# A change to a kernel

A Trainium2 kernel in raw Bass. Each change is traced through the code before it is run; then its result is given, and at the end why.

## The inputs

From the reference program:

~~~python
kernel_name = 'mk_audio_tower_d1_tok_audfeat2048_r4_5f5965'
~~~

The reference program's inputs, by name, type and shape:

~~~text
x: float32 [64, 250, 64]
L0_tok_W: float32 [1024, 512]
L0_tok_b: float32 [512]
L0_tok_g1: float32 [1024]
L0_tok_b1: float32 [1024]
L0_tok_g2: float32 [512]
L0_tok_b2: float32 [512]
L0_attn_Wq: float32 [512, 512]
L0_attn_Wk: float32 [512, 512]
L0_attn_Wv: float32 [512, 512]
L0_attn_Wo: float32 [512, 512]
L0_attn_gamma: float32 [32]
L0_attn_beta: float32 [32]
L0_ffn_gate_w: float32 [64, 512]
L0_ffn_w_gate: float32 [64, 512, 352]
L0_ffn_w_up: float32 [64, 512, 352]
L0_ffn_w_down: float32 [64, 352, 512]
L0_ffn_sw_gate: float32 [512, 704]
L0_ffn_sw_up: float32 [512, 704]
L0_ffn_sw_down: float32 [704, 512]
~~~

## The kernel

This version passes the check below. Parts that the changes do not touch are left out, as marked.

~~~python
from contextlib import ExitStack
import concourse.bass as bass
from concourse import mybir
ALU = mybir.AluOpType
ACT = mybir.ActivationFunctionType
AX = mybir.AxisListType
F32 = mybir.dt.float32
F16 = mybir.dt.float16
U32 = mybir.dt.uint32
P = 128
SEQ = 15
TILE = 8 * SEQ
EPS_TOK, EPS = 1e-6, 1e-5
TOP = 6
CAP = 64
BANK = 512
def build(nc, x, x_cols, w_tok, b_tok, gb1, g2, b2, wq_t, wk_t, wv_t, wo_t, gamma, beta, gate_t,
          w_gate, w_up, w_down, w_rest, sw_gate, sw_up, sw_down, out):
    TOK, IN = x.shape
    HID = w_tok.shape[1]
    TILES = TOK // TILE
    KI, KH = IN // P, HID // P
    D = gamma.shape[0]
    HEADS = HID // D
    E, _, I = w_gate.shape
    IC = [(c * P, min(P, I - c * P)) for c in range(-(-I // P))]
# ... lines 27 to 29 left out
    EPAIRS = E // 2
    ROUND = 4
    ROUNDS = EPAIRS // ROUND
    SH = SI // 2
# ... lines 34 to 37 left out
    with ctx:
# ... lines 39 to 41 left out
        def sem(name, first=0):
            s = ctx.enter_context(nc.semaphore(name))
            start[name] = first
            return s
        def done(eng, s, n, each=1):
            eng.wait_ge(s, (n + 1) * each + start[s.name])
        def reusable(eng, s, n, depth):
            assert start[s.name] >= depth
            eng.wait_ge(s, n + 1 + start[s.name] - depth)
        def held(eng, s, value, carrier):
            eng.wait_ge(s, value)
            eng.sem_inc(carrier, 1)
        bank = [ctx.enter_context(nc.psum_tensor(f"bank{i}", [P, BANK], F32)) for i in range(8)]
# ... lines 55 to 58 left out
        H = h_mem[0:TILE, 0:TILES * HID].rearrange("p (t n) -> p t n", t=TILES)
        X2T = sb("X2T", [P, KH, TOK])
        logits = sb("logits", [TILE, TILES, E])
        ident = sb("ident", [P, P])
        FULL = I // P
# ... lines 64 to 70 left out
        RING = 2 * GU + WD
        ring0 = sb("ring0", [P, RING])
        WORDS = KI * HID + 4 * KH * HID
        wmem = sb("wmem", [P, WORDS])
        wt = wmem[:, 0:KI * HID].rearrange("p (c n) -> p c n", c=KI)
        def attn_w(i):
            a = KI * HID + i * KH * HID
            return wmem[:, a:a + KH * HID].rearrange("p (c n) -> p c n", c=KH)
        wq, wk, wv, wo = (attn_w(i) for i in range(4))
        assert KH * SI <= KI * HID and KH * SI + 2 * len(HC) * HID <= 3 * KH * HID
        swg = wmem[:, 0:KH * SI].rearrange("p (c n) -> p c n", c=KH)
        swu = wmem[:, KI * HID:KI * HID + KH * SI].rearrange("p (c n) -> p c n", c=KH)
        swd = wmem[:, KI * HID + KH * SI:KI * HID + KH * SI + 2 * len(HC) * HID]\
            .rearrange("p (c n) -> p c n", c=2 * len(HC))
        gt = sb("gt", [P, KH, E])
        ring1 = sb("ring1", [P, RING])
        work_words = {0: 0, 2: 0}
        WORK = 11712
        work = sb("work", [P, WORK])
        def carve(part, words):
            a = work_words[part]
            work_words[part] += words
            assert work_words[part] <= WORK, (part, work_words)
            return work[:, a:a + words]
        xT = carve(0, KI * TILE).rearrange("p (c q) -> p c q", c=KI)
        xin = carve(0, IN).rearrange("p (c q) -> p c q", c=KI)
        a_n = carve(0, HID).rearrange("p (c q) -> p c q", c=KH)
        aT = carve(0, KH * TILE).rearrange("p (c q) -> p c q", c=KH)
        kT = carve(0, KH * TILE).rearrange("p (c q) -> p c q", c=KH)
        qT = carve(0, KH * TILE).rearrange("p (c q) -> p c q", c=KH)
# ... lines 101 to 108 stand in the diff
        vv = carve(0, HID)
# ... lines 110 to 116 stand in the diff
        s_row = h_mem[0:TILE, TILES * HID:TILES * HID + HID]
        slots = carve(0, TOP * CAP // 2).bitcast(F16).rearrange("p (k s) -> p k s", k=TOP)
        chosen = carve(0, TOP * E // 2).bitcast(F16).rearrange("p (k e) -> p k e", k=TOP)
        placed = carve(0, TOP * E).rearrange("p (k e) -> p k e", k=TOP)
        x2 = carve(0, HID).rearrange("p (c q) -> p c q", c=KH)
        zeros = ring1[:, RING - 2 * HID:RING]
        s_x = carve(2, KH * TILE).rearrange("p (c q) -> p c q", c=KH)
        s_a = carve(2, SI).rearrange("p (a n) -> p a n", a=2)
        s_hT = carve(2, 2 * len(HC) * TILE).rearrange("p (c q) -> p c q", q=TILE)
        s_y = carve(2, HID)
        assert work_words[2] <= KI * TILE + IN + HID
        work_words[2] = KI * TILE + IN + HID
        xgT = [carve(2, KH * P).rearrange("p (c q) -> p c q", c=KH) for _ in range(2)]
# ... lines 130 to 133 left out
        wo_at = KI * HID + 3 * KH * HID
        sw_end = KH * SI
        assert 2 * FULL * HID <= KH * HID and sw_end + 2 * HID <= KI * HID
        third = slot_of(h_mem[:, 0:GU], h_mem[:, GU:2 * GU], wmem[:, wo_at:wo_at + 2 * FULL * HID],
                        wmem[:, sw_end:sw_end + 2 * HID])
        wslot = [ring_slot(ring0), ring_slot(ring1), third]
# ... lines 140 to 145 left out
        gb = sb("gb", [P, KI, 2])
# ... lines 147 to 152 left out
        rs = sb("rs", [TILE, 4])
# ... lines 154 to 162 left out
        chosen_place = sb("chosen_place", [TILE, TOP])
        mask = sb("mask", [TILE, E], F16)
        before = sb("before", [TILE, E], F16)
        upper = sb("upper", [TILE, TILE], F16)
        ones_b = sb("ones_b", [TILE, TILE], F16)
        token_no = sb("token_no", [TILE, 1])
        empty_row = sb("empty_row", [P, 1])
        out_half = sb("out_half", [P, 1])
        rowsum = sb("rowsum", [TILE, TILES])
        token = sb("token", [P, EPAIRS])
        row_f = sb("row_f", [P, EPAIRS])
        row_in = sb("row_in", [P, EPAIRS], U32)
        row_out = sb("row_out", [P, EPAIRS], U32)
# ... lines 176 to 182 stand in the diff
        rows_mm = sem("rows_mm")
        w_fold = sem("w_fold")
        row_ok = sem("row_ok")
        w_qk_in = [sem(f"w_qk_in{i}") for i in range(2)]
        w_v_in = sem("w_v_in")
        gam_in = sem("gam_in")
        qk_fold = [sem(f"qk_fold{i}") for i in range(2)]
        bet_ok = sem("bet_ok")
        w_o_in = sem("w_o_in")
        small_in = sem("small_in")
        rows_in = sem("rows_in")
        x_first_in = [sem(f"x_first_in{i}") for i in range(3)]
        xT_first_in = [sem(f"xT_first_in{i}") for i in range(2)]
        x_in = sem("x_in")
        carry_p = sem("carry_p")
# ... lines 198 to 201 left out
        h_mm = sem("h_mm", 1)
        h_add = sem("h_add", 1)
# ... lines 204 to 276 left out
        def tile_rows(a, t, c):
            return a[bass.ds(t * TILE, TILE), :].rearrange("t (c q) -> t c q", c=c)
        def columns_of_x(t):
            return x_cols[bass.ds(t * P, P), :].rearrange("p (c q) -> p c q", c=KI)
        gamma_row = gamma.rearrange("(a d) -> a d", a=1)
        beta_row = beta.rearrange("(a d) -> a d", a=1)
        def piece(sp, i, k, pair):
            if k < 2:
                of = (w_gate, w_up)[k][2 * pair:2 * pair + 2].rearrange("e (p c) i -> p e (c i)", p=P)
                to = wslot[i][k].rearrange("p (e n) -> p e n", e=2)
            else:
                n = P if k == 2 else I - FULL * P
                of, to = (w_down, w_rest)[k - 2][pair * n:pair * n + n, :], wslot[i][k][0:n]
            sp.dma_start(to, of).then_inc(w_in[i][k], 16)
# ... lines 291 to 296 left out
            return v[0:TILE, :].rearrange("p (h d) -> p h d", d=D)
        def bcast_head(r):
            return r[:, :].unsqueeze(1).to_broadcast([TILE, HEADS, D])
        def per_head(s):
            return s.unsqueeze(2).to_broadcast([TILE, 2 * HEADS, D])
        RT_MASK, RT_PLACE, RT_ONE_HOT, RT_STEPS = 8, 9, 12, 13
        RT_CHOICE = 3
        def place_bank(t):
            return bank[2] if isinstance(t, int) and t + 4 >= TILES else bank[0]
        def list_bank(t):
            return bank[4] if isinstance(t, int) and t + 3 >= TILES else bank[7]
        LISTED = 3
        ZEROED = 16 * (2 + ALL // (2 * P))
# ... lines 310 to 334 stand in the diff
            sp.dma_start(gt[:, :, :], gate_t.rearrange("(p c) n -> p c n", p=P)).then_inc(w_o_in, 16)
            load_pair(sp, 0, 0)
            def dense_turn(t, columns, rows):
                if columns:
                    done(sp, h_mm, t + 2)
                    sp.dma_start(xT, columns_of_x(t + 3)).then_inc(xT_in, 16)
                if rows:
                    done(sp, x_mv, t + 3)
                    sp.dma_start(xin[0:TILE], tile_rows(x, t + 4, KI)).then_inc(x_in, 16)
                done(sp, r_add, t)
                sp.dma_start(out[bass.ds(t * TILE, TILE), :].rearrange("t (a n) -> t a n", a=1),
                             H[:, bass.ds(t, 1), :]).then_inc(h_out, 16)
# ... lines 347 to 351 left out
            done(sp, h_mm, 1)
            load_pair(sp, 1, 1)
            with sp.Fori(1, TILES - 4) as t:
                dense_turn(t, True, True)
            dense_turn(TILES - 4, True, False)
            done(sp, h_mm, TILES - 1)
# ... lines 358 to 402 left out
        def _(pool):
            def pool_done(s, n):
                if isinstance(n, int):
                    return done(pool, s, n)
                held(pool, s, n + 1 + start[s.name], carry_p)
            for s in (added_all, s_added):
                pool.sem_inc(s, start[s.name])
            nc.gpsimd.memset(ident[:, :], 0.0)
# ... lines 411 to 413 left out
            nc.gpsimd.affine_select(out=ident[:, :], in_=ident[:, :], compare_op=ALU.not_equal, fill=1.0,
# ... lines 415 to 423 left out
                pool.wait_ge(consts, 4 + n)
            nc.gpsimd.iota(expert_no[:, :], pattern=[[1, E]], base=0, channel_multiplier=0,
                           allow_small_or_imprecise_dtypes=True)
            nc.gpsimd.iota(token_no[:, :], pattern=[[0, 1]], base=1, channel_multiplier=1,
                           allow_small_or_imprecise_dtypes=True)
            nc.gpsimd.iota(empty_row[:, :], pattern=[[0, 1]], base=TOK + 1, channel_multiplier=1,
                           allow_small_or_imprecise_dtypes=True)
            nc.gpsimd.memset(before[:, :], 0.0)
            nc.gpsimd.memset(token[:, :], 0.0).then_inc(consts, 1)
            def mask_scores(t):
                for g in range(KH):
                    pool_done(s_sq, t * KH + g)
# ... lines 436 to 441 stand in the diff
            pool.dma_start(table[TOK:ALL, :], zeros[0:CAP, 0:ROW]).then_inc(zero_out, 16)
# ... lines 443 to 449 stand in the diff
                nc.gpsimd.indirect_dma_start(
                    out=xg[q], out_offset=None, in_=table,
                    in_offset=bass.IndirectOffsetOnAxis(ap=list_in[:, q:q + 1], axis=0),
                    bounds_check=ALL - 1, oob_is_err=True).then_inc(xg_in[q], 16)
            def gather_again(q, pair):
                pool_done(xg_tp, pair - ROUND)
                pool_done(w_cp, pair - ROUND)
                gather(q, pair)
            def add_shared(t, pairs):
                pool_done(sy_ev, t)
                pool.dma_start(out[bass.ds(t * TILE, TILE), :], s_y[0:TILE, :], accum_op=ALU.add).then_inc(added, 16)
                pool.wait_ge(added, 16 * (pairs + t) + 16)
# ... lines 462 to 491 left out
        def _(act_):
            for s in (k_ev, s_sq, lg_ev, x2T_ev, silu, xg_ev, y_ev, shT_ev, sy_ev):
                act_.sem_inc(s, start[s.name])
            def by_chunk(b, n=KH):
                return b[:, 0:n * TILE].rearrange("p (c q) -> p c q", c=n)
            def root(k, before, after, t, e):
                done(act_, before, t)
                nc.scalar.activation(sd[:, k:k + 1], mv[:, k, 1:2], ACT.Sqrt, bias=e[0:TILE, 0:1])\
                    .then_inc(after, 1)
            def a_turned(t):
                done(act_, a_tp, t)
                reusable(act_, qkv_mm, 3 * t + 2, 3)
                nc.scalar.copy(aT, by_chunk(bank[3])).then_inc(a_ev, 1)
            def v_taken(t):
                done(act_, qkv_mm, 3 * t + 2)
                if not isinstance(t, int) or t:
                    done(act_, pv_mm, t - 1)
                nc.scalar.copy(vv[0:TILE, :], bank[6][0:TILE, :]).then_inc(v_ev, 1)
            def qk_squared(t):
                reusable(act_, qk_v, t, 1)
                for b in range(2):
                    done(act_, qk_g, 2 * t + b)
                    half = slice(b * HID, (b + 1) * HID)
                    nc.scalar.activation(sq[0:TILE, half], qk[0:TILE, half], ACT.Square).then_inc(qk_sq, 1)
            def row_of_h(t):
                return H[:, bass.ds(t, 1), :].rearrange("p a (q c) -> p (a c) q", c=KH)
            def a_normed(t):
                done(act_, a_nb, t)
                reusable(act_, a_tp, t, 1)
                nc.scalar.activation(a_n[0:TILE], row_of_h(t), ACT.Identity, bias=nb[:, 2:3], scale=rs[:, 2:3])\
                    .then_inc(a_ok, 1)
            def x2_normed(t):
                done(act_, r_nb, t)
                reusable(act_, x2_tp, t, 1)
                if not isinstance(t, int) or t:
                    act_.wait_ge(x2_out, 16 * t)
                nc.scalar.activation(x2[0:TILE], row_of_h(t), ACT.Identity, bias=nb[:, 3:4], scale=rs[:, 3:4])\
                    .then_inc(x2_ok, 1)
            def qk_root(t):
                done(act_, qk_v, t)
                nc.scalar.activation(hsd[:, :], hvar[:, :], ACT.Sqrt, bias=eps[0:TILE, 0:1], scale=1.0 / D)\
                    .then_inc(qk_sd, 1)
            def k_turned(t):
                done(act_, qk_tp, 2 * t + 1)
                reusable(act_, s_mm, 4 * t + 3, 4)
                nc.scalar.copy(kT, by_chunk(bank[1])).then_inc(k_ev, 1)
            def scores_squared(t, groups):
                for g in groups:
                    done(act_, s_mm, t * KH + g)
                    nc.scalar.activation(att[0:TILE, g, :], score_bank[g][0:TILE, 0:4 * TILE],
                                         ACT.Square, scale=float(D) ** -0.5).then_inc(s_sq, 1)
            def x2_turned(t):
                done(act_, x2_tp, t)
                reusable(act_, lg_mm, t, 1)
                nc.scalar.copy(x2_now, by_chunk(bank[3])).then_inc(x2_ev, 1)
            def x2_kept(t):
                nc.scalar.copy(X2T[:, :, bass.ds(t * TILE, TILE)], by_chunk(bank[3])).then_inc(x2T_ev, 1)
            def logits_taken(t):
                done(act_, lg_mm, t)
                if not isinstance(t, int) or t:
                    act_.wait_ge(rt, RT_STEPS * (t - 1) + RT_CHOICE)
                nc.scalar.copy(logits_now[:, :], bank[3][0:TILE, 0:E]).then_inc(lg_ev, 1)
            def dense_turn(t, first=False, columns=True, rows=True, more=True):
                k_turned(t)
                if not first:
# ... lines 557 to 561 left out
                if not first:
# ... lines 563 to 567 left out
                if more:
                    qk_squared(t + 1)
                if columns:
                    root(2, a_mv, a_sd, t + 2, eps)
                if more:
                    qk_root(t + 1)
                if columns:
                    a_normed(t + 2)
                if not more:
                    return
                v_taken(t + 1)
                if columns:
                    a_turned(t + 2)
# ... lines 581 to 588 stand in the diff
            a_turned(0)
            root(0, x_mv, x_sd, 1, eps_tok)
            root(1, h_mv, h_sd, 1, eps_tok)
            root(0, x_mv, x_sd, 2, eps_tok)
            qk_squared(0)
            v_taken(0)
            root(2, a_mv, a_sd, 1, eps)
            qk_root(0)
            a_normed(1)
            a_turned(1)
            dense_turn(0, first=True)
            dense_turn(1)
            with act_.Fori(2, TILES - 3) as t:
# ... lines 602 to 605 left out
            def s_gated(t, h):
                done(act_, sgu_mm, 2 * t + h)
                reusable(act_, sh_tp, 2 * t + h, 2)
                nc.scalar.activation(s_a[0:TILE, h, :], bank[5][0:TILE, 0:SH], ACT.Silu).then_inc(s_silu, 1)
            def s_turned(t, h):
                done(act_, sh_tp, 2 * t + h)
                reusable(act_, sy_mm, t, 1)
                full = SH // P
                c = h * len(HC)
                nc.scalar.copy(s_hT[:, c:c + full, :],
                               bank[7][:, 0:full * TILE].rearrange("p (c q) -> p c q", q=TILE))
                nc.scalar.copy(s_hT[0:SH - full * P, c + full, :],
                               bank[7][0:SH - full * P, full * TILE:(full + 1) * TILE]).then_inc(shT_ev, 1)
            def s_result(t):
                done(act_, sy_mm, t)
                reusable(act_, s_added, t, 1)
                nc.scalar.copy(s_y[0:TILE, :], bank[5][0:TILE, :]).then_inc(sy_ev, 1)
# ... lines 623 to 629 left out
            act_.wait_ge(rt, (TILES - 1) * RT_STEPS + RT_CHOICE)
# ... lines 631 to 634 left out
            def turned(q, pair):
                done(act_, xg_tp, pair)
                reusable(act_, u_mm, pair, 2)
                nc.scalar.copy(xgT[q % 2], bank[2][:, :].rearrange("p (c q) -> p c q", c=KH)).then_inc(xg_ev, 1)
            def gated(q, pair):
                done(act_, g_mm, pair)
                reusable(act_, h_tp, pair, 2)
                nc.scalar.activation(act[q % 2], bank[0][:, 0:I], ACT.Silu).then_inc(silu, 1)
            def result(q, pair):
                done(act_, y_mm, pair)
                reusable(act_, added_all, pair, ROUND)
                nc.scalar.copy(ys[q], bank[4][:, :]).then_inc(y_ev, 1)
            def expert_turn(q, p, r):
                if not isinstance(p, int) or p + 1 < EPAIRS:
                    gated(q + 1, p + 1)
                shared = not isinstance(p, int) or r + 1 < TILES
                if q == ROUND - 1 and shared:
                    s_result(r + 1)
                if not isinstance(p, int) or p + 2 < EPAIRS:
# ... lines 654 to 659 left out
                elif q == 1:
                    s_turned(r + 1, 0)
                    s_gated(r + 1, 1)
                elif q == 2:
# ... lines 664 to 667 left out
            with act_.Fori(0, ROUNDS - 1) as r:
# ... lines 669 to 673 left out
        def _(v):
            for s in (h_add, qk_v, q_ev, o_ok, list_add, h_ok, hT_ev):
# ... lines 676 to 680 left out
            def patch_stats(t):
                if isinstance(t, int) and t < 3:
                    v.wait_ge(x_first_in[t], 16)
                else:
                    held(v, x_in, 16 * (t - 3) + 16, carry_v)
                of = x_first[t] if isinstance(t, int) and t < 3 else xin
                for b in range(2):
                    ins = nc.vector.bn_stats(st_x[:, b, :], of[0:TILE, b * KI // 2:(b + 1) * KI // 2, :]
                                             .rearrange("p c q -> p (c q)"))
                ins.then_inc(x_st, 1)
                held(v, x_st, t + 1, carry_v)
                nc.vector.bn_aggr(mv[:, 0, :], st_x[:, :, :].rearrange("p a b -> p (a b)")).then_inc(x_mv, 1)
            def norm_stats(k, t, s_in, s_st, s_mv):
                held(v, s_in, t + 1 + start[s_in.name], carry_v)
                nc.vector.bn_stats(st_h[:, k - 1, :], H[:, bass.ds(t, 1), :].rearrange("p a n -> p (a n)"))\
                    .then_inc(s_st, 1)
                held(v, s_st, t + 1, carry_v)
                nc.vector.bn_aggr(mv[:, k, :], st_h[:, k - 1, :]).then_inc(s_mv, 1)
            def inverse(k, t, s_sd, s_rs):
# ... lines 700 to 717 stand in the diff
                                               b_row[0:TILE, :].unsqueeze(1), ALU.mult, ALU.add).then_inc(x_bias, 1)
            def token_row(t):
# ... lines 720 to 726 stand in the diff
            def token_norm(t):
                row = H[:, bass.ds(t, 1), :]
                done(v, h_mv, t)
                nc.vector.scalar_tensor_tensor(row, row, mv[:, 1, 0:1], g2r[0:TILE, :].unsqueeze(1),
                                               ALU.subtract, ALU.mult).then_inc(h_g, 1)
                inverse(1, t, h_sd, h_rs)
                done(v, h_g, t)
                nc.vector.scalar_tensor_tensor(row, row, rs[:, 1:2], b2r[0:TILE, :].unsqueeze(1),
                                               ALU.mult, ALU.add).then_inc(h_b, 1)
            def scale_and_bias(k, t, s_sd, s_rs, s_nb):
                inverse(k, t, s_sd, s_rs)
                nc.vector.tensor_scalar(nb[:, k:k + 1], mv[:, k, 0:1], rs[:, k:k + 1], -1.0, ALU.mult, ALU.mult)\
                    .then_inc(s_nb, 1)
# ... lines 740 to 742 left out
            def q_turned(t):
                done(v, qk_tp, 2 * t)
                reusable(v, s_mm, 4 * t + 3, 4)
                nc.vector.tensor_copy(qT, bank[0][:, 0:4 * TILE].rearrange("p (g q) -> p g q", g=KH)).then_inc(q_ev, 1)
            def divided(t):
                done(v, pv_mm, t)
                reusable(v, o_ok, t, 1)
# ... lines 750 to 753 left out
                reusable(v, o_mm, t, 1)
                nc.vector.tensor_tensor(oT.rearrange("p c q -> p (c q)"), bank[7][:, 0:4 * TILE], zi, ALU.mult)\
                    .then_inc(o_ok, 1)
            def with_beta(t, b):
                done(v, qkv_mm, 2 if isinstance(t, int) and t == 0 and b else 3 * t + b)
                reusable(v, qk_tp, 2 * t + b, 2)
# ... lines 760 to 763 left out
            def heads_folded(i, steps):
                w = (wq, wk)[i].rearrange("p c (h d) -> p (c h) d", d=D)
                if 0 in steps:
                    v.wait_ge(gam_in, 16)
                    v.wait_ge(w_qk_in[i], 16)
                    nc.vector.tensor_tensor(w, w, gam[:, :].unsqueeze(1).to_broadcast([P, KH * HEADS, D]), ALU.mult)\
                        .then_inc(qk_fold[i], 1)
                if 1 in steps:
                    v.wait_ge(qk_fold[i], 1)
                    nc.vector.tensor_reduce(head_mean, w, AX.X, ALU.add).then_inc(qk_fold[i], 1)
                if 2 in steps:
                    v.wait_ge(qk_fold[i], 2)
                    nc.vector.scalar_tensor_tensor(w, head_mean.unsqueeze(2).to_broadcast([P, KH * HEADS, D]), -1.0 / D, w,
                                                   ALU.mult, ALU.add).then_inc(qk_fold[i], 1)
            def beta_centred():
# ... lines 779 to 781 left out
                nc.vector.tensor_scalar(hvar[:, 0:1], hvar[:, 0:1], 1.0 / D, None, ALU.mult).then_inc(bet_ok, 1)
# ... lines 783 to 785 left out
            def qk_variance(t):
                done(v, qk_sq, 2 * t + 1)
                nc.vector.tensor_reduce(hvar[:, :], heads(sq), AX.X, ALU.add).then_inc(qk_v, 1)
            def qk_scaled(t):
# ... lines 790 to 792 left out
                nc.vector.tensor_tensor(heads(qk), heads(qk), per_head(hsd[:, :]), ALU.mult).then_inc(qk_ok, 1)
            def residual(t):
                done(v, o_mm, t)
                row = H[:, bass.ds(t, 1), :]
                nc.vector.tensor_tensor(row, bank[3][0:TILE, :].unsqueeze(1), row, ALU.add).then_inc(r_add, 1)
# ... lines 798 to 800 left out
            def route_mask(t):
                held(v, lg_ev, t + 1 + start[lg_ev.name], carry_v)
                nc.vector.max(best[:, :], logits_now[:, :]).then_inc(rt, 1)
                v.wait_ge(rt, routed(t, 1))
                nc.vector.tensor_scalar(logits[:, bass.ds(t, 1), :], logits_now[:, :].unsqueeze(1), best[:, 0:1],
# ... lines 806 to 808 left out
                held(v, rt, routed(t, RT_CHOICE), carry_v)
                nc.vector.max(best[:, :], choice[:, :]).then_inc(rt, 1)
                held(v, rt, routed(t, 4), carry_v)
# ... lines 812 to 815 left out
                reusable(v, idx_mm, t, 1)
                nc.vector.tensor_tensor(chosen[0:TILE], expert_no[:, :].unsqueeze(1).to_broadcast([TILE, TOP, E]),
                                        bestf[:, 0:TOP].unsqueeze(2).to_broadcast([TILE, TOP, E]), ALU.is_equal)\
# ... lines 819 to 822 left out
            def route_place(t):
                done(v, place_mm, t)
                nc.vector.tensor_tensor(placed[0:TILE], chosen[0:TILE],
                                        place_bank(t)[0:TILE, 0:E].unsqueeze(1).to_broadcast([TILE, TOP, E]), ALU.mult)\
                    .then_inc(rt, 1)
                nc.vector.tensor_tensor(before[:, :], before[:, :], mask[:, :], ALU.add).then_inc(rt, 1)
            def route_slots(t):
                held(v, rt, routed(t, RT_PLACE), carry_v)
                nc.vector.tensor_reduce(chosen_place[:, :], placed[0:TILE], AX.X, ALU.add).then_inc(rt, 1)
                held(v, rt, routed(t, RT_PLACE + 2), carry_v)
                for n in range(TOP):
                    ins = nc.vector.tensor_scalar(slots[0:TILE, n, :], expert_no[:, :], chosen_place[:, n:n + 1],
                                                  token_no[:, 0:1], ALU.is_equal, ALU.mult)
                ins.then_inc(rt, 1)
                held(v, rt, routed(t, RT_ONE_HOT), carry_v)
# ... lines 838 to 842 left out
            def columns_of(t):
                done(v, h_mm, TILES - 1)
                nc.vector.tensor_copy(s_x, X2T[:, :, bass.ds(t * TILE, TILE)]).then_inc(sx_cp, 1)
            def s_gated(t, h):
                done(v, s_silu, 2 * t + h)
                nc.vector.tensor_tensor(s_a[0:TILE, h, :], s_a[0:TILE, h, :], bank[6][0:TILE, 0:SH], ALU.mult)\
                    .then_inc(sh_ok, 1)
            def dense_turn(t, first=False, rows=True, route=True, lists=True):
                q_turned(t)
                if not first:
# ... lines 853 to 876 left out
            def last_turns():
# ... lines 878 to 893 left out
                q_turned(t)
                scale_and_bias(3, t - 1, r_sd, r_rs, r_nb)
                route_list(t - 3)
                route_mask(t - 2)
                route_place(t - 2)
                route_slots(t - 2)
                divided(t)
                s_gated(0, 0)
                route_list(t - 2)
                route_mask(t - 1)
                residual(t)
                scale_and_bias(3, t, r_sd, r_rs, r_nb)
# ... lines 906 to 921 stand in the diff
            token_row(0)
            token_stats(0)
# ... lines 924 to 930 stand in the diff
            token_row(1)
            token_stats(1)
            heads_folded(1, (0, 1, 2))
            with_beta(0, 0)
            patch_stats(2)
            token_norm(1)
            with_beta(0, 1)
            scale_and_bias(0, 2, x_sd, x_rs, x_nb)
            a_stats(1)
            qk_variance(0)
            qk_scaled(0)
            v.wait_ge(consts, 7)
            nc.vector.tensor_scalar(empty_row[CAP:P, :], empty_row[CAP:P, :], float(-CAP), None, ALU.add)
            dense_turn(0, first=True, route=False, lists=False)
            dense_turn(1, route=False, lists=False)
            dense_turn(2, lists=False)
            with v.Fori(3, TILES - 3) as t:
# ... lines 948 to 959 left out
            nc.vector.tensor_tensor(logits[:, :, :], logits[:, :, :], rowsum[:, :].unsqueeze(2).to_broadcast(by_tile),
                                    ALU.mult).then_inc(sc, 1)
# ... lines 962 to 964 left out
            nc.vector.tensor_scalar(row_f[:, :], token[:, :], 0.0, empty_row[:, 0:1], ALU.is_equal, ALU.mult)\
# ... lines 966 to 974 left out
            def gated(q, pair, r, more):
                i = q % 2
                v.wait_ge(xg_in[q], 16 * r + 16)
                reusable(v, h_ok, pair, 1)
                for h in range(2):
                    ins = nc.vector.tensor_copy(w_now[CAP * h:CAP * h + CAP, q:q + 1],
                                                xg[q][CAP * h:CAP * h + CAP, bass.ds(2 * pair + HID + h, 1)])
                ins.then_inc(w_cp, 1)
# ... lines 983 to 987 left out
                nc.vector.scalar_tensor_tensor(act[i], act[i], w_now[:, q:q + 1], bank[1][:, 0:I],
                                               ALU.mult, ALU.mult).then_inc(h_ok, 1)
            def turned(q, pair):
                i = q % 2
                done(v, h_tp, pair)
                reusable(v, y_mm, pair, 2)
# ... lines 994 to 997 left out
                reusable(v, added_all, pair, ROUND)
                nc.vector.tensor_copy(list_out[:, q:q + 1], row_out[:, bass.ds(pair, 1)]).then_inc(list_out_cp, 1)
            def expert_turn(q, p, r):
                looped = not isinstance(p, int)
# ... lines 1002 to 1012 left out
            with v.Fori(0, ROUNDS - 2) as r:
# ... lines 1014 to 1016 left out
                expert_turn(p % ROUND, p, p // ROUND)
        @block.tensor
        def _(pe):
            for s in (h_mm, a_tp, qkv_mm, qk_tp, s_mm, pv_mm, o_mm, x2_tp, lg_mm, idx_mm, xg_tp,
                      g_mm, u_mm, h_tp, y_mm, sh_tp, sy_mm):
                pe.sem_inc(s, start[s.name])
            id_t = ident[0:TILE, 0:TILE]
            def turned(b, of, n=KH):
                for c in range(n):
                    ins = pe.transpose(b[:, c * TILE:(c + 1) * TILE], of[0:TILE, c, :], id_t)
                return ins
            def product(b, of, w, n=KH, cols=HID):
                for c in range(n):
# ... lines 1030 to 1046 stand in the diff
            def a_columns(t):
                done(pe, a_ok, t)
                if not isinstance(t, int) or t >= 2:
                    done(pe, r_add, t - 2)
                elif t:
                    done(pe, a_ev, t - 1)
                turned(bank[3], a_n).then_inc(a_tp, 1)
            def routed(t, n):
                return RT_STEPS * t + n
            def queue_places(t):
                pe.wait_ge(rt, routed(t, RT_MASK))
                if isinstance(t, int) and t + 4 >= TILES:
                    done(pe, h_add, TILES - 1)
# ... lines 1060 to 1064 left out
            def slot_lists(t):
                pe.wait_ge(rt, routed(t, RT_ONE_HOT))
                if isinstance(t, int) and t + 3 == TILES:
                    done(pe, s_sq, TILES * KH - 1)
                if isinstance(t, int) and t + 3 > TILES:
# ... lines 1070 to 1072 left out
                for n in range(TOP):
                    for h in range(2):
                        ins = pe.matmul(b[CAP * h:CAP * h + CAP, 0:EPAIRS], slots[0:TILE, n, :], by_half[:, h, n, :],
                                        start=(n == 0), stop=(n == TOP - 1), skip_group_check=True,
                                        tile_position=(0, CAP * h))
                ins.then_inc(idx_mm, 1)
            def qkv(t, parts):
                if 0 in parts:
                    done(pe, a_ev, t)
                    reusable(pe, s_sq, t * KH + 3, 4)
                for b in parts:
                    if isinstance(t, int) and t == 0:
# ... lines 1085 to 1089 left out
            def qk_columns(t):
                done(pe, qk_ok, t)
                if not isinstance(t, int) or t >= 3:
# ... lines 1093 to 1095 left out
            def scores(t):
# ... lines 1097 to 1099 left out
                for g in range(KH):
                    for j in range(4):
                        rows = slice(D * j, D * j + D)
                        ins = pe.matmul(score_bank[j][0:TILE, g * TILE:(g + 1) * TILE], kT[rows, g, :],
                                        qT[rows, g, :], start=True, stop=True, skip_group_check=True,
                                        tile_position=(D * j, 0))
                        if g == KH - 1:
                            ins.then_inc(s_mm, 1)
            def heads_sums(t):
                reusable(pe, o_ok, t, 1)
                if not isinstance(t, int) or t >= 3:
                    done(pe, list_add, t - 3)
                for j in range(4):
                    done(pe, s_ok, t * KH + j)
                    cols = slice(j * TILE, (j + 1) * TILE)
                    for b in range(KH):
                        h = 4 * b + j
                        rhs = att[0:TILE, j, b * TILE:(b + 1) * TILE]
                        pe.matmul(bank[7][D * b:D * b + D, cols], vv[0:TILE, h * D:(h + 1) * D], rhs,
                                  start=(j == 0), stop=True, skip_group_check=True, tile_position=(0, D * b))
                        ins = pe.matmul(bank[0][D * b:D * b + D, cols], ones[:, :], rhs,
                                        start=(j == 0), stop=True, skip_group_check=True,
                                        tile_position=(0, D * b))
                ins.then_inc(pv_mm, 1)
            def attention_out(t):
                done(pe, o_ok, t)
                if not isinstance(t, int) or t:
                    done(pe, lg_ev, t - 1)
                product(bank[3], oT, wo).then_inc(o_mm, 1)
            def x2_columns(t):
                done(pe, x2_ok, t)
                if not isinstance(t, int) or t + 2 < TILES:
# ... lines 1132 to 1137 left out
            def s_gate_up(t, h, parts=(0, 1)):
                if 0 in parts:
                    if h == 0:
                        done(pe, sx_cp, t)
                        reusable(pe, sy_ev, t, 1)
                    else:
                        done(pe, sh_ok, 2 * t)
                for part in parts:
                    b, w = ((5, swg), (6, swu))[part]
                    for c in range(KH):
                        ins = pe.matmul(bank[b][0:TILE, 0:SH], s_x[:, c, :], w[:, c, h * SH:(h + 1) * SH],
                                        start=(c == 0), stop=(c == KH - 1))
                if 1 in parts:
                    ins.then_inc(sgu_mm, 1)
            def s_inner(t, h):
                done(pe, sh_ok, 2 * t + h)
                reusable(pe, shT_ev, 2 * t + h, 1)
                for c, (a, w) in enumerate(HC):
                    ins = pe.transpose(bank[7][0:w, c * TILE:(c + 1) * TILE], s_a[0:TILE, h, a:a + w], id_t)
                ins.then_inc(sh_tp, 1)
            def s_down(t, h):
                done(pe, shT_ev, 2 * t + h)
                for c, (a, w) in enumerate(HC):
                    k = h * len(HC) + c
                    ins = pe.matmul(bank[5][0:TILE, :], s_hT[0:w, k, :], swd[0:w, k, :],
                                    start=(k == 0), stop=(k == 2 * len(HC) - 1))
                if h:
                    ins.then_inc(sy_mm, 1)
            def dense_turn(t, first=False, product_too=True, route=True, lists=True):
                def part(a, b):
                    if product_too:
                        tokens(t + 2, (a, b))
                qk_columns(t)
                part(0, 2)
# ... lines 1172 to 1174 left out
                part(2, 4)
                if not first:
                    x2_columns(t - 1)
                part(4, 6)
                if not first:
                    gate_logits(t - 1)
                part(6, KI)
# ... lines 1182 to 1185 left out
                if first:
# ... lines 1187 to 1190 left out
            def last_turns():
# ... lines 1192 to 1212 left out
                heads_sums(t)
                s_gate_up(0, 0, (1,))
                slot_lists(t - 2)
                attention_out(t)
                s_gate_up(0, 1, (0,))
                queue_places(t - 1)
                s_inner(0, 0)
                x2_columns(t)
                gate_logits(t)
                slot_lists(t - 1)
                s_gate_up(0, 1, (1,))
                queue_places(t)
                s_inner(0, 1)
# ... lines 1226 to 1254 stand in the diff
            dense_turn(2, lists=False)
            with pe.Fori(3, TILES - 2) as t:
                dense_turn(t)
            last_turns()
            def rows(q, pair, r):
                pe.wait_ge(xg_in[q], 16 * r + 16)
                reusable(pe, xg_ev, pair, 1)
                for c in range(KH):
                    ins = pe.transpose(bank[2][:, c * P:(c + 1) * P], xg[q][:, c * P:(c + 1) * P], ident[:, :])
                ins.then_inc(xg_tp, 1)
            def gate_up(q, pair):
                i = q % 2
                gate, up, _, _ = wslot[pair % SLOTS]
                done(pe, xg_ev, pair)
                reusable(pe, h_ok, pair, 1)
                for b, w, s in ((0, gate, g_mm), (1, up, u_mm)):
                    w = w.rearrange("p (e c i) -> p e c i", e=2, c=KH)
                    landed(pe, b, pair)
                    for c in range(KH):
                        for h in range(2):
                            ins = pe.matmul(bank[b][CAP * h:CAP * h + CAP, 0:I], xgT[i][:, c, CAP * h:CAP * h + CAP],
                                            w[:, h, c, :], start=(c == 0), stop=(c == KH - 1))
                    ins.then_inc(s, 1)
            def inner(q, pair):
                done(pe, h_ok, pair)
                reusable(pe, hT_ev, pair, 1)
                for c, (a, w) in enumerate(IC):
                    ins = pe.transpose(bank[3][0:w, c * P:(c + 1) * P], act[q % 2][:, a:a + w], ident[:, :])
                ins.then_inc(h_tp, 1)
            def down(q, pair):
# ... lines 1285 to 1290 left out
                reusable(pe, y_ev, pair, 1)
                for c, (a, w) in enumerate(IC):
                    for h in range(2):
                        of = whole[:, h, c, :] if c < FULL else rest[0:w, h, :]
                        ins = pe.matmul(bank[4][CAP * h:CAP * h + CAP, :], hT[i][0:w, c, CAP * h:CAP * h + CAP],
                                        of, start=(c == 0), stop=(c == len(IC) - 1))
                ins.then_inc(y_mm, 1)
            def expert_turn(q, p, r):
# ... lines 1299 to 1306 left out
                if shared:
                    if q == 0:
                        s_gate_up(r + 1, 0)
                    elif q == 1:
                        s_inner(r + 1, 0)
                        s_gate_up(r + 1, 1)
                    elif q == 2:
# ... lines 1314 to 1322 left out
_INS = ['x', 'x_cols', 'w_tok', 'b_tok', 'gb1', 'g2', 'b2', 'wq_t', 'wk_t', 'wv_t', 'wo_t', 'gamma', 'beta', 'gate_t',
        'w_gate', 'w_up', 'w_down', 'w_rest', 'sw_gate', 'sw_up', 'sw_down']
def layout(inputs):
# ... lines 1326 to 1332 left out
    g = {
        'x': rows, 'x_cols': rows.reshape(-1, TILE, P, n_in // P).transpose(0, 2, 3, 1).reshape(-1, n_in // P * TILE),
        'w_tok': a['L0_tok_W'], 'b_tok': a['L0_tok_b'].reshape(1, -1),
        'gb1': np.stack([a['L0_tok_g1'].reshape(P, -1), a['L0_tok_b1'].reshape(P, -1)], axis=2),
# ... lines 1337 to 1350 left out
def kernel(**inputs):
# ... lines 1352 to 1358 left out
    hid = arrays['w_tok'].shape[1]
# ... lines 1360 to 1363 left out
~~~

## The check

Each version is built for the chip and then run in the instruction-level simulator with its race detector on. The run must end, and the outputs must be finite and agree with the reference within bounds. A version can fail by a data race, a semaphore race, a deadlock, NaN or inf, wrong values, a read of memory that it has not written, or a refusal by the build. The simulator fills memory that was never written with NaN and refuses most reads of bytes that still belong to an earlier tile. The race detector takes semaphore waits and drains, with what follows from them, as order. Queue order serves between TensorE's matmuls and transposes, except in the row-tile case below; on another engine it does not order a compute instruction's write after an earlier compute instruction's read, whatever the distance. It also counts as data races, when nothing orders them, two engines on one PSUM bank and 32-partition quadrant, reads included; two matmuls from different row tiles of one tiling mode into one bank and quadrant; and two Pool instructions in which different Q7 cores both read or both write the same 16 partitions, the cores being counted from each operand's start partition. A wait on an engine's compute instruction covers its earlier compute instructions. Most reads of SBUF or PSUM bytes last written under another tensor's name are refused, padding included.

## Change 1, to the kernel above

~~~diff
--- before.py
+++ after.py
@@ -101,8 +101,10 @@
         qk = carve(0, 2 * HID)
         sq = carve(0, 2 * HID)
         zi = sq[:, 0:KH * TILE]
-        sums = sq[0:2, 0:HID]
-        row_of = sq[0:2, HID:HID + 2 * P].rearrange("p (a n) -> p a n", a=2)
+        EXTRA = 2
+        LOW = TILE // 32 * 32
+        sums = sq[LOW:TILE + EXTRA, 0:HID]
+        row_of = sq[LOW:TILE + EXTRA, HID:HID + 2 * P].rearrange("p (a n) -> p a n", a=2)
         head_mean = sq[:, HID + 2 * P:HID + 2 * P + KH * HEADS]
         att_mem = carve(0, KH * 4 * TILE)
         att = att_mem.rearrange("p (g n) -> p g n", g=KH)
@@ -110,7 +112,8 @@
         oT = carve(0, KH * TILE).rearrange("p (c q) -> p c q", c=KH)
         x2_now = oT
         x_first = [xin, qk.rearrange("p (c q) -> p c q", c=KI), att_mem[:, 0:IN].rearrange("p (c q) -> p c q", c=KI)]
-        xT_first = [xT, ring1[:, 0:KI * TILE].rearrange("p (c q) -> p c q", c=KI)]
+        xT_first = [ring1[:, KI * TILE:KI * (2 * TILE + EXTRA)].rearrange("p (c q) -> p c q", c=KI),
+                    ring1[:, 0:KI * TILE].rearrange("p (c q) -> p c q", c=KI)]
         b2r = carve(0, HID)
         g2r = carve(0, HID)
         b_row = carve(0, HID)
@@ -176,7 +179,8 @@
         list_in = sb("list_in", [P, ROUND], U32)
         list_out = sb("list_out", [P, ROUND], U32)
         w_now = sb("w_now", [P, ROUND])
-        w_tok_in = [sem(f"w_tok_in{i}") for i in range(2)]
+        w_tok_in = [sem(f"w_tok_in{i}") for i in range(4)]
+        x_scaled = sem("x_scaled")
         xT_in = sem("xT_in")
         sums_mm = sem("sums_mm")
         sums_ev = sem("sums_ev")
@@ -310,25 +314,25 @@
         block = ctx.enter_context(nc.Block())
         @block.sync
         def _(sp):
+            sp.dma_start(gb[:, :, :], gb1).then_inc(small_in, 16)
+            sp.dma_start(xT, columns_of_x(0)).then_inc(xT_first_in[0], 16)
+            for h in range(4):
+                part = slice(h * KI // 4, (h + 1) * KI // 4)
+                sp.dma_start(wt[:, part, :], w_tok.rearrange("(p c) n -> p c n", p=P)[:, part, :]).then_inc(w_tok_in[h], 16)
             sp.dma_start(xin[0:TILE], tile_rows(x, 0, KI)).then_inc(x_first_in[0], 16)
-            sp.dma_start(gb[:, :, :], gb1).then_inc(small_in, 16)
-            for h in range(2):
-                half = slice(h * KI // 2, (h + 1) * KI // 2)
-                sp.dma_start(wt[:, half, :], w_tok.rearrange("(p c) n -> p c n", p=P)[:, half, :]).then_inc(w_tok_in[h], 16)
-            sp.dma_start(xT, columns_of_x(0)).then_inc(xT_first_in[0], 16)
-            sp.dma_start(x_first[1][0:TILE], tile_rows(x, 1, KI)).then_inc(x_first_in[1], 16)
+            sp.dma_start(xT_first[1], columns_of_x(1)).then_inc(xT_first_in[1], 16)
             sp.dma_start(b_row[0:TILE, :], b_tok.to_broadcast([TILE, HID])).then_inc(rows_in, 16)
             sp.dma_start(gam[:, :], gamma_row.to_broadcast([P, D])).then_inc(gam_in, 16)
             sp.dma_start(wq, wq_t.rearrange("(p c) n -> p c n", p=P)).then_inc(w_qk_in[0], 16)
-            sp.dma_start(xT_first[1], columns_of_x(1)).then_inc(xT_first_in[1], 16)
             sp.dma_start(g2r[0:TILE, :], g2.to_broadcast([TILE, HID])).then_inc(rows_in, 16)
             sp.dma_start(b2r[0:TILE, :], b2.to_broadcast([TILE, HID])).then_inc(rows_in, 16)
             sp.dma_start(bet[:, :], beta_row.to_broadcast([TILE, D])).then_inc(rows_in, 16)
+            done(sp, x_scaled, 0)
+            sp.dma_start(xT, columns_of_x(2)).then_inc(xT_in, 16)
+            sp.dma_start(x_first[1][0:TILE], tile_rows(x, 1, KI)).then_inc(x_first_in[1], 16)
             sp.dma_start(wk, wk_t.rearrange("(p c) n -> p c n", p=P)).then_inc(w_qk_in[1], 16)
             sp.dma_start(wv, wv_t.rearrange("(p c) n -> p c n", p=P)).then_inc(w_v_in, 16)
             sp.dma_start(x_first[2][0:TILE], tile_rows(x, 2, KI)).then_inc(x_first_in[2], 16)
-            done(sp, h_mm, 0)
-            sp.dma_start(xT, columns_of_x(2)).then_inc(xT_in, 16)
             done(sp, x_mv, 0)
             sp.dma_start(xin[0:TILE], tile_rows(x, 3, KI)).then_inc(x_in, 16)
             sp.dma_start(wo, wo_t.rearrange("(c p) n -> p c n", p=P)).then_inc(w_o_in, 16)
@@ -436,6 +440,13 @@
                     v4 = att[0:TILE, g, :].rearrange("p (j q) -> p j q", j=4)
                     nc.gpsimd.tensor_tensor(v4, v4, seen[:, :].unsqueeze(1).to_broadcast([TILE, 4, TILE]),
                                             ALU.mult).then_inc(s_ok, 1)
+            def columns_scaled(t):
+                if isinstance(t, int):
+                    pool.wait_ge(xT_in, 16 * (t - 2) + 16)
+                else:
+                    held(pool, xT_in, 16 * (t - 2) + 16, carry_p)
+                nc.gpsimd.tensor_tensor(xT, xT, gb[:, :, 0:1].to_broadcast([P, KI, TILE]), ALU.mult).then_inc(x_scaled, 1)
+            columns_scaled(2)
             pool.wait_ge(w_o_in, 32)
             nc.gpsimd.memset(zeros, 0.0).then_inc(mem_zero, 1)
             pool.wait_ge(mem_zero, 1)
@@ -443,7 +454,10 @@
             pool.dma_start(out[TOK:ALL, :], zeros[0:CAP, 0:HID]).then_inc(zero_out, 16)
             for a in range(ALL, 2 * ALL, 2 * P):
                 pool.dma_start(out[a:a + 2 * P, :].rearrange("(p r) n -> p (r n)", p=P), zeros).then_inc(zero_out, 16)
-            with pool.Fori(0, TILES) as t:
+            with pool.Fori(0, TILES - 3) as t:
+                mask_scores(t)
+                columns_scaled(t + 3)
+            with pool.Fori(TILES - 3, TILES) as t:
                 mask_scores(t)
             def gather(q, pair):
                 pool_done(list_cp, pair)
@@ -581,8 +595,8 @@
             act_.wait_ge(consts_v, 1)
             nc.scalar.activation(warm[:, :], eps[:, :], ACT.Sqrt)
             root(0, x_mv, x_sd, 0, eps_tok)
-            done(act_, sums_mm, KI - 1)
-            nc.scalar.copy(sums[:, :], bank[5][0:2, :]).then_inc(sums_ev, 1)
+            done(act_, h_mm, 0)
+            nc.scalar.copy(sums[:, :], bank[2][LOW:TILE + EXTRA, :]).then_inc(sums_ev, 1)
             root(1, h_mv, h_sd, 0, eps_tok)
             root(2, a_mv, a_sd, 0, eps)
             a_normed(0)
@@ -700,18 +714,20 @@
                 done(v, s_sd, t)
                 nc.vector.reciprocal(rs[:, k:k + 1], sd[:, k:k + 1]).then_inc(s_rs, 1)
                 done(v, s_rs, t)
-            def w_folded():
+            def columns_scaled(t):
                 v.wait_ge(small_in, 16)
-                for c in range(KI):
-                    done(v, sums_mm, c)
-                    nc.vector.tensor_scalar(wt[:, c, :], wt[:, c, :], gb[:, c, 0:1], None, ALU.mult).then_inc(w_fold, 1)
+                v.wait_ge(xT_first_in[t], 16)
+                if t == 0:
+                    nc.vector.tensor_copy(xT_first[0][:, :, TILE:TILE + EXTRA], gb[:, :, :])
+                nc.vector.tensor_tensor(xT_first[t][:, :, 0:TILE], (xT, xT_first[1])[t],
+                                        gb[:, :, 0:1].to_broadcast([P, KI, TILE]), ALU.mult).then_inc(x_scaled, 1)
             def rows_folded():
                 done(v, rows_mm, 1)
                 nc.vector.tensor_copy(s_row[:, :], bank[3][0:TILE, :]).then_inc(w_fold, 1)
                 v.wait_ge(rows_in, 64)
                 nc.vector.tensor_tensor(b_row[0:TILE, :], b_row[0:TILE, :], bank[4][0:TILE, :], ALU.add)\
                     .then_inc(w_fold, 1)
-                v.wait_ge(w_fold, KI + 2)
+                v.wait_ge(w_fold, 2)
             def token_bias(t):
                 done(v, x_nb, t)
                 nc.vector.scalar_tensor_tensor(H[:, bass.ds(t, 1), :], s_row[:, :].unsqueeze(1), nb[:, 0:1],
@@ -720,7 +736,8 @@
                 done(v, h_mm, t)
                 done(v, x_bias, t)
                 row = H[:, bass.ds(t, 1), :]
-                nc.vector.scalar_tensor_tensor(row, bank[2][0:TILE, :].unsqueeze(1), rs[:, 0:1], row,
+                b = bank[1] if isinstance(t, int) and t == 1 else bank[2]
+                nc.vector.scalar_tensor_tensor(row, b[0:TILE, :].unsqueeze(1), rs[:, 0:1], row,
                                                ALU.mult, ALU.add).then_inc(h_add, 1)
             def token_stats(t):
                 norm_stats(1, t, h_add, h_st, h_mv)
@@ -906,16 +923,19 @@
                 route_place(t - 1)
                 route_slots(t - 1)
                 route_list(t - 1)
+            columns_scaled(0)
             patch_stats(0)
             v.wait_ge(consts, 2)
             for h in range(2):
                 nc.vector.memset(out_half[CAP * h:CAP * h + CAP, :], float(h * ALL - 1))
             for a in range(2):
-                ins = nc.vector.tensor_scalar(row_of[:, a, :], ident[0:2, a:a + 1].to_broadcast([2, P]),
-                                              1.0, None, ALU.mult)
+                ins = nc.vector.tensor_copy(row_of[:, a, :], ident[LOW:TILE + EXTRA, TILE + a:TILE + a + 1]
+                                            .to_broadcast([TILE + EXTRA - LOW, P]))
             ins.then_inc(row_ok, 1)
             scale_and_bias(0, 0, x_sd, x_rs, x_nb)
-            w_folded()
+            columns_scaled(1)
+            heads_folded(0, (0, 1, 2))
+            rows_folded()
             heads_folded(0, (0, 1))
             rows_folded()
             token_bias(0)
@@ -924,7 +944,6 @@
             patch_stats(1)
             token_norm(0)
             a_stats(0)
-            heads_folded(0, (2,))
             beta_centred()
             scale_and_bias(0, 1, x_sd, x_rs, x_nb)
             token_bias(1)
@@ -1030,17 +1049,18 @@
                     ins = pe.matmul(b[0:TILE, 0:cols], of[:, c, :], w[:, c, :], start=(c == 0), stop=(c == n - 1))
                 return ins
             def tokens(t, chunks=(0, KI)):
+                first = isinstance(t, int) and t < 2
                 if chunks[0] == 0:
-                    if isinstance(t, int) and t < 2:
-                        pe.wait_ge(xT_first_in[t], 16)
-                    else:
-                        pe.wait_ge(xT_in, 16 * (t - 2) + 16)
-                    reusable(pe, h_add, t, 1)
+                    done(pe, x_scaled, t)
+                    if not (first and t):
+                        reusable(pe, h_add, t, 1)
+                of = xT_first[t] if first else xT
+                b = bank[1] if first and t else bank[2]
+                n = TILE + EXTRA if first and not t else TILE
                 for c in range(*chunks):
-                    if isinstance(t, int) and t == 0:
-                        done(pe, w_fold, c)
-                    of = xT_first[t] if isinstance(t, int) and t < 2 else xT
-                    ins = pe.matmul(bank[2][0:TILE, :], of[:, c, :], wt[:, c, :], start=(c == 0), stop=(c == KI - 1),
+                    if first and not t and c % 2 == 0:
+                        pe.wait_ge(w_tok_in[c // 2], 16)
+                    ins = pe.matmul(b[0:n, :], of[:, c, 0:n], wt[:, c, :], start=(c == 0), stop=(c == KI - 1),
                                     skip_group_check=True)
                 if chunks[1] == KI:
                     ins.then_inc(h_mm, 1)
@@ -1226,29 +1246,21 @@
                 s_down(0, 0)
                 slot_lists(t)
                 s_down(0, 1)
-            def column_sums(c):
-                pe.wait_ge(w_tok_in[2 * c // KI], 16)
-                pe.matmul(bank[5][0:2, :], gb[:, c, :], wt[:, c, :], start=(c == 0), stop=(c == KI - 1),
-                          skip_group_check=True).then_inc(sums_mm, 1)
-            pe.wait_ge(small_in, 16)
-            for c in range(KI):
-                column_sums(c)
-                if c >= KI // 2:
-                    tokens(0, (c - KI // 2, c - KI // 2 + 1))
-            tokens(0, (KI // 2, KI - 2))
+            tokens(0)
+            tokens(1, (0, 2))
             done(pe, sums_ev, 0)
             done(pe, row_ok, 0)
             for a in range(2):
-                pe.matmul(bank[3 + a][:, :], row_of[:, a, :], sums[:, :], start=True, stop=True).then_inc(rows_mm, 1)
-            tokens(0, (KI - 2, KI))
-            tokens(1)
+                pe.matmul(bank[3 + a][:, :], row_of[:, a, :], sums[:, :], start=True, stop=True,
+                          tile_position=(LOW, 0)).then_inc(rows_mm, 1)
+            tokens(1, (2, KI))
+            tokens(2, (0, 4))
             a_columns(0)
-            done(pe, w_fold, KI)
+            done(pe, w_fold, 1)
             qkv(0, (0,))
             qkv(0, (2,))
-            tokens(2, (0, 2))
             qkv(0, (1,))
-            tokens(2, (2, KI))
+            tokens(2, (4, KI))
             a_columns(1)
             dense_turn(0, first=True, product_too=False, route=False, lists=False)
             dense_turn(1, route=False, lists=False)
~~~

### Trace

1. The diff in order.
 - `sums` and `row_of` move to partitions 96..121 (`LOW` = 96, `EXTRA` = 2).
 - `xT_first[0]` becomes a slice of `ring1`.
 - `w_tok_in` grows to 4, and `x_scaled` is new.
 - The SP loads are reordered.
 - Pool gains `columns_scaled(t)`, and its loop splits at TILES-3.
 - ScalarE copies `sums` from `bank[2]` after `h_mm`.
 - `w_folded` gives way to VectorE `columns_scaled`, and the last `w_fold` wait drops from KI+2 to 2.
 - `token_row(1)` reads `bank[1]`.
 - The VectorE prologue gains `columns_scaled(0)`, `columns_scaled(1)`, `heads_folded(0, (0, 1, 2))` and `rows_folded()`. It loses `w_folded()` and the later `heads_folded(0, (2,))`.
 - `tokens` waits `x_scaled`, and the PE prologue is reordered.

2. Shapes. TILE = 120. The `L0_tok_W` shape [1024, 512] and `a_n` of HID words split by KH give KH = 4 and HID = 512; the two-way `bn_stats` and `x_first` aliasing `qk` of 2*HID words give IN = 1024 and KI = 8. `ring1[:, 960:1936]` holds 8 x 122 = 976 words, and `xT_first[1]` ends at 960. No overlap. `c % 2 == 0` gives waits on `w_tok_in[0..3]`, each covering 2 chunks. These fit.

3. Does the extended matmul produce the sums legally? For t = 0, n = 122, so the output is `bank[2][0:122]`. Columns 120 and 121 of the stationary operand are the `gb` values copied in `columns_scaled(0)`. That copy precedes the scaled product on VectorE, whose increment carries `x_scaled` = 1, and a wait on an instruction covers the earlier ones. ScalarE copies partitions 96..121 after `h_mm`, an access starting at a quadrant. The read by `token_row(0)` of `bank[2]` on VectorE could meet that ScalarE read. However, `token_row(0)` follows `rows_folded`, which waits `rows_mm` >= 2. PE issued those matmuls after `sums_ev`, so the conflict is closed.

4. Are the row products right? `row_of[:, a, :]` reads `ident[96:122, 120+a]`, which is 1 only at partition 120+a, so the sum picks that row. Both operands start at partition 96 and `tile_position=(96, 0)` matches. K is 26. The zeros on the other rows multiply finite products of `bank[2]`. Correct.

5. `x_scaled` increments: VectorE gives two, Pool gives the rest. SP waits for 1, then loads xT for tile 2. Pool waits `xT_in` >= 16 and increments. Is Pool's increment ordered after VectorE's second? VectorE's `columns_scaled(1)` stands behind `patch_stats(0)` and `scale_and_bias(0, 0)`, and Pool's printed lines wait for neither. PE's `done(pe, x_scaled, 1)` waits for 2, which VectorE one plus Pool one could meet. `xT_first[1]` could then be read by `tokens(1)` while VectorE scales it. The suspicion stays open: it is a possible mixed meeting of a wait, with a data race on `xT_first[1]` as its effect.

6. The VectorE prologue now reads, in order: `columns_scaled(1)`, `heads_folded(0, (0, 1, 2))`, `rows_folded()`, `heads_folded(0, (0, 1))`, `rows_folded()`, `token_bias(0)`. The last three were context lines and remain. Of the `heads_folded` and `rows_folded` calls, only the later `heads_folded(0, (2,))` was removed. Steps 0 and 1 and the row fold therefore run twice.

7. `qk_fold[0]` by hand. First call: the product gives 1, the reduce waits 1 and gives 2, and the centring waits 2 and gives 3. `rows_folded` then issues two instructions, `w_fold` goes to 2, and `wait_ge(w_fold, 2)` covers every earlier VectorE instruction. The centring write of `wq` is therefore ordered before the second call.
 Second call: the product writes `wq` in place and will raise `qk_fold[0]` to 4. The next line is `v.wait_ge(qk_fold[i], 1)`, and the value is already 3, so it passes at once. `tensor_reduce(head_mean, w, ...)` then reads the same `wq` words behind the write with no effective wait.
 Does VectorE queue order serve? The Trainium skill's VectorE page says the per-instruction drain does not make a same-engine read-after-write safe, and the check takes only waits and drains as order. Nothing printed separates the two instructions. This is a data race on every schedule.

8. Second `rows_folded`: `done(v, rows_mm, 1)` and `rows_in` 64 are already met. `s_row` is rewritten and `b_row` gains `bank[4]` again, raising `w_fold` to 3 and 4. The closing `wait_ge(w_fold, 2)` is stale. `token_bias(0)` first waits `x_nb`, met long before, and reads `s_row` and `b_row` unordered behind those writes. This is a second race of the same kind.

9. Values, if races were ignored: `wq` becomes (w*gamma - mean)*gamma without a second centring, and `b_row` holds the `bank[4]` term twice. Is PE's read of `wq` racing too? `qkv(0, ...)` waits `a_ev`, which follows statistics that VectorE issues after both folds, so that read is ordered. The wrong numbers would surface only at the end comparison.

10. Deadlock? PE's `tokens(0)` needs `x_scaled` 1 and the weights. `rows_mm` needs `sums_ev` and `row_ok`, and ScalarE needs `h_mm`. PE's `tokens(1)` needs `x_scaled` 2, which VectorE gives before it waits on `rows_mm`. SP has issued all four `rows_in` loads and `wq` before its own wait. No cycle appears here.

11. Pool's loops: `columns_scaled(t + 3)` for t = 0..TILES-4 covers tiles 3..TILES-1, with `columns_scaled(2)` ahead. The count matches one `xT_in` each. xT is rewritten by SP after `h_mm` of the tile three back, so that reuse holds.

12. Weighing. The repeated fold gives an unordered write and read of `wq` on VectorE, then of `s_row` and `b_row`, on every schedule. The `x_scaled` mixture is the rival and would read as a semaphore race. Wrong values come only after a full run. The expected first failure is a data race.

Verdict before the run: it fails with a data race (chance of passing: 3 in 100).

### Result

The version failed with a semaphore race.

~~~text
SemaphoreRace: Pool (I-517) increments semaphore 104:x_scaled from 2 to 3 and is not ordered after PE (I-2862)'s wait for it >= 2, which can be met by DVE (I-1584) (incremented it to 2) and also by this update: on hardware the wait may pass after either.
~~~

## Trying a fix

Step 5 found it: DVE I-1584 raises `x_scaled` to 2, but Pool I-517 raises it unordered, so PE I-2862's wait may count either. Pool must wait for 2 before `columns_scaled(2)`. The repeated fold of steps 6 to 8 goes too, as does a cycle through `h_add`.

~~~diff
--- before.py
+++ after.py
@@ -447,4 +447,5 @@
                     held(pool, xT_in, 16 * (t - 2) + 16, carry_p)
                 nc.gpsimd.tensor_tensor(xT, xT, gb[:, :, 0:1].to_broadcast([P, KI, TILE]), ALU.mult).then_inc(x_scaled, 1)
+            done(pool, x_scaled, 1)
             columns_scaled(2)
             pool.wait_ge(w_o_in, 32)
@@ -937,6 +938,4 @@
             heads_folded(0, (0, 1, 2))
             rows_folded()
-            heads_folded(0, (0, 1))
-            rows_folded()
             token_bias(0)
             token_row(0)
@@ -1054,5 +1053,5 @@
                     done(pe, x_scaled, t)
                     if not (first and t):
-                        reusable(pe, h_add, t, 1)
+                        reusable(pe, h_add, 1 if isinstance(t, int) and t == 2 else t, 1)
                 of = xT_first[t] if first else xT
                 b = bank[1] if first and t else bank[2]
~~~

Pool's increment now follows both VectorE increments. Unpatched, `tokens(2, (0, 4))` waits for `token_row(1)`, which needs `x_sd` of tile 1; ScalarE gives that behind `a_turned(0)`, which needs the later `a_columns(0)`. Tile 1 uses `bank[1]`, so `bank[2]` needs only tile 0's `h_add`, and the cycle opens. One fold leaves `qk_fold[0]` at 3 and `w_fold` at 2. Left-out waits on these counts remain the risk. Chance of passing: 80 in 100.

The patched version passed the check.

The pass confirms the order that Pool's new wait supplies: its increment follows both of VectorE's, so the fault is cured at its source. The three hunks ran together, so none of them is proven alone; the patched version was not run on a chip. Given up is overlap: Pool's product of tile 2 can no longer run beside `columns_scaled(1)`. A semaphore for Pool's increments alone should keep it.

## Why change 1 failed

The rule: an update that a wait for at least a count did not count, but that could meet it in place of one that it counted, is safe only if ordered after the wait, or after the increments that it counted. The detector applies it whatever the timing. Before the change, `xT_first_in[t]` and `xT_in` kept the first tiles' waits apart from the later ones.

A second rule holds for `h_add`: a bank's reuse must wait for that bank's last readers. A wait for a tile that has moved to another bank asks for more than that and can, as here, close a cycle.

A chip can be harmed: engines are unsynchronized except through semaphores by the Trainium skill's architecture page, so PE could read `xT_first[1]` unscaled or half scaled. The simulated order did not do so.

The trace in hindsight. Step 5 found the defect, "which VectorE one plus Pool one could meet", then left it "open", and step 12 ranked it as a mere rival to something "on every schedule". That ranking treats the semaphore race as a matter of timing.

Position also favoured it. The repeated `heads_folded(0, (0, 1))` stands behind `done(v, rows_mm, 1)`, and PE issues those matmuls only after `tokens(1, (0, 2))` has waited on `x_scaled`. The second fold therefore cannot start before that wait passes; Pool's increment likely came first.

Steps 7 to 9 describe a real second fault, the duplicated folds with stale waits; its race report and its wrong values were not shown by a run. The patched version drops both repeated calls. Step 11 says xT is rewritten after "the tile three back"; `done(sp, h_mm, t + 2)` before loading tile t + 3 is the tile just before.

Step 10 missed the cycle that the forecast of the try traces. In the failing version `tokens(2, (0, 4))` waits for `h_add` at 3, which `token_row(1)` must meet; the patched version waits there for 2, which `token_row(0)` meets. The semaphore race was reported first, so this deadlock was not shown by a run. The cycle also makes the end of step 9 false: with PE stopped there, the wrong numbers could not reach "the end comparison".

To carry over. When a change lets two engines increment one semaphore, check for each wait value whether any other mix of their increments reaches it, and whether every increment that the wait does not count is ordered after that wait or after the increments that it counted. Treat a missing order as a fault for the checker, even if the timing looks unlikely.
